# Two-step cross-attention block with layer norms and a gated recurrent feed-forward

A Trainium2 kernel in raw Bass, and a series of changes to it. Each change is traced through the code, then its result is given.

The kernel handles four slabs of 512 rows (two row groups times two steps). For each slab it computes attention scores against 77 keys, a softmax with its row maximum, the attended values, a residual with layer norm, four gate and head products, and a tanh output. The tensor queue does matmuls and transposes into eight PSUM banks, the scalar queue does exponentials, tanh and the high halves of split operands, the vector queue does statistics, normalisation and low halves, and the gpsimd queue does reciprocal roots and weight low halves. Slab 0 is worked in two parts of two tiles, and the gate products cycle through the four `p_ring` banks, which setup steps and slabs 0 and 1 also borrow. All order between queues comes from explicit counting semaphores, so each reuse of a PSUM bank rests on a wait that covers its last reader.

## The inputs

The reference program's inputs, by name, type and shape:

~~~text
x: float32 [2, 1024, 256]
ctx_1024: float32 [2, 77, 256]
L0_xattn_W: float32 [256, 256]
L0_xattn_b: float32 [256]
L0_ffn_wf: float32 [256, 256]
L0_ffn_uf: float32 [256, 256]
L0_ffn_bf: float32 [256]
L0_ffn_wi: float32 [256, 256]
L0_ffn_ui: float32 [256, 256]
L0_ffn_bi: float32 [256]
L0_ffn_wc: float32 [256, 256]
L0_ffn_uc: float32 [256, 256]
L0_ffn_bc: float32 [256]
L0_ffn_wo: float32 [256, 256]
L0_ffn_uo: float32 [256, 256]
L0_ffn_bo: float32 [256]
L0_ffn_in_c: float32 [256]
~~~

## The kernel

This version passes the check below.

~~~python
from contextlib import ExitStack
import concourse.bass as bass
from concourse import mybir
F32 = mybir.dt.float32
F32R = mybir.dt.float32r
ALU = mybir.AluOpType
ACT = mybir.ActivationFunctionType
AX = mybir.AxisListType
P = 128
STEPS, ROWS, D = 2, 1024, 256
KEYS = 77
KC = D // P
GROUPS = 2
SLAB = ROWS // GROUPS
TILES = SLAB // P
SLABS = GROUPS * STEPS
EPS = 1e-5
GATES = 3
HEAD = 3
IDLE = 32
RING = 4
CW_COLS = D + STEPS * KEYS
V_GATE, V_ATTN, V_C0, V_COUNT = 0, GATES * KC, GATES * KC + KC, GATES * KC + 2 * KC
def build(nc, x, xT, vec_cw, wT, uT, bo, out):
    with ExitStack() as ctx:
        def sb(name, shape, dt=F32):
            return ctx.enter_context(nc.sbuf_tensor(name, shape, dt))
        def psum(name):
            return ctx.enter_context(nc.psum_tensor(name, [P, 512], F32))
        def sem(name):
            return ctx.enter_context(nc.semaphore(name))
        X = sb("X", [P, SLABS, TILES, D])
        XT = sb("XT", [P, 2, KC, SLAB])
        vec_CW = sb("vec_CW", [P, V_COUNT + KC * CW_COLS])
        vec = vec_CW[:, 0:V_COUNT]
        CW = vec_CW[:, V_COUNT:].rearrange("p (k c) -> p k c", k=KC)
        W = sb("W", [P, KC, HEAD + 1, D])
        U = sb("U", [P, KC, HEAD + 1, D])
        W_hi = sb("W_hi", [P, KC, HEAD + 1, D], F32R)
        W_lo = sb("W_lo", [P, KC, HEAD + 1, D], F32R)
        U_hi = sb("U_hi", [P, KC, HEAD + 1, D], F32R)
        U_lo = sb("U_lo", [P, KC, HEAD + 1, D], F32R)
        bo_all = sb("bo_all", [P, D])
        ident = sb("ident", [P, P])
        mean_w = sb("mean_w", [P, P])
        neg_half = sb("neg_half", [P, TILES])
        T_T = sb("T_T", [P, KC, STEPS * KEYS])
        Tc_T = sb("Tc_T", [P, KC, STEPS * KEYS])
        w_stats = sb("w_stats", [P, KC, 6])
        w_mean = sb("w_mean", [P, KC, 2])
        W_c = sb("W_c", [P, KC, D])
        b_c = sb("b_c", [P, KC])
        T_rows = sb("T_rows", [KEYS, STEPS, D])
        bias0 = sb("bias0", [P, GATES * KC])
        bias1 = sb("bias1", [P, GATES * KC])
        bias_u = sb("bias_u", [P, GATES * KC])
        st1 = sb("st1", [P, SLABS, TILES, 6])
        mv1 = sb("mv1", [P, SLABS, TILES, 2])
        ve1 = sb("ve1", [P, SLABS, TILES])
        rstd1 = sb("rstd1", [P, SLABS, TILES])
        st2 = sb("st2", [P, SLABS, TILES, 6])
        mv2 = sb("mv2", [P, SLABS, TILES, 2])
        ve2 = sb("ve2", [P, SLABS, TILES])
        rstd2 = sb("rstd2", [P, SLABS, TILES])
        row_max = sb("row_max", [P, SLABS, TILES])
        exp_bias = sb("exp_bias", [P, SLABS, TILES])
        row_sum = sb("row_sum", [P, SLABS, TILES])
        row_rec = sb("row_rec", [P, SLABS, TILES])
        probs = sb("probs", [P, SLABS, TILES, KEYS])
        probs_n = sb("probs_n", [P, SLABS, TILES, KEYS])
        probs_T = sb("probs_T", [KEYS, 2, SLAB])
        H = sb("H", [P, 2, TILES, D])
        HT_hi = sb("HT_hi", [P, SLABS, KC, SLAB], F32R)
        HT_lo = sb("HT_lo", [P, SLABS, KC, SLAB], F32R)
        gate = sb("gate", [P, GATES, KC, SLAB])
        keep = sb("keep", [P, KC, SLAB])
        add = sb("add", [P, KC, SLAB])
        C = sb("C", [P, 2, KC, SLAB])
        C_hi = sb("C_hi", [P, 2, KC, SLAB], F32R)
        C_lo = sb("C_lo", [P, 2, KC, SLAB], F32R)
        head = sb("head", [P, TILES, STEPS, D])
        warm = sb("warm", [P, 1])
        idle = sb("idle", [P, IDLE], mybir.dt.bfloat16)
        p_scores = psum("p_scores")
        p_probsT = psum("p_probsT")
        p_slab = [psum(f"p_slab{k}") for k in range(2)]
        p_ring = [psum(f"p_ring{k}") for k in range(RING)]
        p_head_c = [p_scores, p_probsT, *p_slab]
        p_t = (p_slab[1], p_ring[2])
        p_tc = (p_probsT, p_slab[0])
        p_bmean = p_ring[1]
        def p_score(s, a):
            return p_ring[3] if s == 1 or a == 2 else p_scores
        def p_turn(s, a):
            return p_ring[2] if (s, a) == (0, 2) else p_probsT
        def p_att(s):
            return (p_ring[3], p_ring[2]) if s == 1 else p_slab
        def p_hT(s, a):
            return p_ring[1:3] if (s, a) == (0, 2) else p_slab
        def parts(s):
            return ((0, 2), (2, TILES)) if s == 0 else ((0, TILES),)
        def quarters(s, a, k):
            return KC * (a // 2) + k + 1 if s == 0 else 2 * KC * s + 2 * (k + 1)
        l_bo, l_w, l_u, l_wo, l_uo = (sem(n) for n in ("l_bo", "l_w", "l_u", "l_wo", "l_uo"))
        l_cw = [sem(f"l_cw{k}") for k in range(KC)]
        l_x = {(s, a): sem(f"l_x{s}_{a}") for s in range(SLABS) for a, _ in parts(s)}
        l_xT = {(s, a): sem(f"l_xT{s}_{a}") for s in range(SLABS) for a, _ in parts(s)}
        stored = [sem(f"stored{j}") for j in range(TILES)]
        s_warm = sem("s_warm")
        s_zero = sem("s_zero")
        s_ident = sem("s_ident")
        s_idle = sem("s_idle")
        s_half = sem("s_half")
        s_mean = sem("s_mean")
        s_whi = sem("s_whi")
        s_wlo = sem("s_wlo")
        s_head_hi = sem("s_head_hi")
        s_head_lo = sem("s_head_lo")
        s_uhi = sem("s_uhi")
        s_ulo = sem("s_ulo")
        s_wst = sem("s_wst")
        s_wmean = sem("s_wmean")
        s_bmean = sem("s_bmean")
        s_bc = sem("s_bc")
        s_tps = sem("s_tps")
        s_tT = sem("s_tT")
        s_wc = sem("s_wc")
        s_tcps = sem("s_tcps")
        s_trows = sem("s_trows")
        s_tc = sem("s_tc")
        s_trc = sem("s_trc")
        s_bps = sem("s_bps")
        s_bu = sem("s_bu")
        s_bias = sem("s_bias")
        s_st1, s_mv1, s_ve1, s_rstd1 = (sem(n) for n in ("s_st1", "s_mv1", "s_ve1", "s_rstd1"))
        s_scores = sem("s_scores")
        s_max = sem("s_max")
        s_ebias = sem("s_ebias")
        s_exp = sem("s_exp")
        s_rec = sem("s_rec")
        s_pn = sem("s_pn")
        s_pT = sem("s_pT")
        s_pTc = sem("s_pTc")
        s_att = sem("s_att")
        s_x1 = sem("s_x1")
        s_st2, s_mv2, s_ve2, s_rstd2 = (sem(n) for n in ("s_st2", "s_mv2", "s_ve2", "s_rstd2"))
        s_h = sem("s_h")
        s_hT = sem("s_hT")
        s_hhi = sem("s_hhi")
        s_hlo = sem("s_hlo")
        s_ring = sem("s_ring")
        s_act = sem("s_act")
        s_keep = sem("s_keep")
        s_add = sem("s_add")
        s_c = sem("s_c")
        s_chi = sem("s_chi")
        s_clo = sem("s_clo")
        s_hc = sem("s_hc")
        s_hb = sem("s_hb")
        s_pre = sem("s_pre")
        s_tanh = sem("s_tanh")
        s_y = [sem("s_y_pool"), sem("s_y_dve")]
        first = {("gates", 0, 0): 0, ("gates", 0, 1): 6, ("gates", 1, 0): 12, ("head", 0): 18,
                 ("gates", 1, 1): 22, ("head", 1): 28}
        def taken(n):
            return n + 1 - TILES * sum(first["head", g] < n for g in range(GROUPS))
        def gate_of(i):
            return i // GATES, i % GATES
        block = ctx.enter_context(nc.Block())
        @block.sync
        def _(sp):
            n = V_COUNT + CW_COLS
            sp.dma_start(vec_CW[:, 0:n], vec_cw[:, 0:n]).then_inc(l_cw[0], 16)
            sp.dma_start(vec_CW[:, n:], vec_cw[:, n:]).then_inc(l_cw[1], 16)
            def load_slab(s):
                if s >= 2:
                    sp.wait_ge(s_scores, TILES * (s - 1))
                for a, b in parts(s):
                    g, t = s // STEPS, s % STEPS
                    rows = x[t, g * SLAB:(g + 1) * SLAB, :].rearrange("(p j) d -> p j d", j=TILES)
                    sp.dma_start(X[:, s, a:b], rows[:, a:b]).then_inc(l_x[s, a], 16)
                    sp.dma_start(XT[:, s % 2, :, a * P:b * P], xT[:, s, :, a * P:b * P]).then_inc(l_xT[s, a], 16)
            load_slab(0)
            sp.dma_start(W[:, :, 0:GATES], wT[:, :, 0:GATES]).then_inc(l_w, 16)
            load_slab(1)
            sp.dma_start(U[:, :, 0:GATES], uT[:, :, 0:GATES]).then_inc(l_u, 16)
            load_slab(2)
            sp.dma_start(U[:, :, HEAD], uT[:, :, HEAD]).then_inc(l_uo, 16)
            sp.dma_start(W[:, :, HEAD], wT[:, :, HEAD]).then_inc(l_wo, 16)
            sp.dma_start(bo_all[:], bo.to_broadcast([P, D])).then_inc(l_bo, 16)
            load_slab(3)
            for g in range(GROUPS):
                for j in range(TILES):
                    sp.wait_ge(s_y[j % 2], g * TILES // 2 + j // 2 + 1)
                    rows = out[:, g * SLAB:(g + 1) * SLAB, :].rearrange("t (p j) d -> p j t d", j=TILES)
                    sp.dma_start(rows[:, j], X[:, STEPS * g:STEPS * (g + 1), j]).then_inc(stored[j], 16)
            for j in range(TILES):
                sp.wait_ge(stored[j], 16 * GROUPS)
        @block.gpsimd
        def _(pool):
            nc.gpsimd.memset(ident[:], 0.0).then_inc(s_zero, 1)
            pool.wait_ge(s_zero, 1)
            nc.gpsimd.affine_select(out=ident[:], in_=ident[:], compare_op=ALU.not_equal, fill=1.0, base=0,
                                    pattern=[[-1, P]], channel_multiplier=1).then_inc(s_ident, 1)
            nc.gpsimd.memset(neg_half[:], -0.5).then_inc(s_half, 1)
            pool.wait_ge(s_half, 1)
            def deviation1(s):
                for a, b in parts(s):
                    pool.wait_ge(s_mv1, TILES * s + b)
                    nc.gpsimd.tensor_scalar(ve1[:, s, a:b], mv1[:, s, a:b, 1], EPS, 1.0, ALU.add,
                                            ALU.mult).then_inc(s_ve1, b - a)
                    pool.wait_ge(s_ve1, TILES * s + b)
                    nc.gpsimd.tensor_tensor(rstd1[:, s, a:b], ve1[:, s, a:b], neg_half[:, a:b],
                                            ALU.pow).then_inc(s_rstd1, b - a)
            def deviation2(s):
                for a, b in parts(s):
                    pool.wait_ge(s_mv2, TILES * s + b)
                    nc.gpsimd.tensor_scalar(ve2[:, s, a:b], mv2[:, s, a:b, 1], EPS, 1.0, ALU.add,
                                            ALU.mult).then_inc(s_ve2, b - a)
                    pool.wait_ge(s_ve2, TILES * s + b)
                    nc.gpsimd.tensor_tensor(rstd2[:, s, a:b], ve2[:, s, a:b], neg_half[:, a:b],
                                            ALU.pow).then_inc(s_rstd2, b - a)
            def lo(w_lo, w, w_hi, ready, count, done):
                pool.wait_ge(ready, count)
                nc.gpsimd.tensor_tensor(w_lo, w, w_hi.bitcast(F32), ALU.subtract).then_inc(done, 1)
            def w_lo(k):
                lo(W_lo[:, k, 0:GATES], W[:, k, 0:GATES], W_hi[:, k, 0:GATES], s_whi, k + 1, s_wlo)
            def u_lo(k):
                lo(U_lo[:, k, 0:GATES], U[:, k, 0:GATES], U_hi[:, k, 0:GATES], s_uhi, k + 1, s_ulo)
            def output(g, j):
                pool.wait_ge(s_tanh, TILES * g + j + 1)
                x1 = X[:, STEPS * g:STEPS * (g + 1), j]
                nc.gpsimd.tensor_tensor(x1, head[:, j], x1, ALU.add).then_inc(s_y[j % 2], 1)
            deviation1(0)
            deviation1(1)
            w_lo(0)
            deviation2(0)
            w_lo(1)
            deviation1(2)
            u_lo(0)
            deviation2(1)
            u_lo(1)
            deviation1(3)
            deviation2(2)
            lo(W_lo[:, :, HEAD], W[:, :, HEAD], W_hi[:, :, HEAD], s_head_hi, 1, s_head_lo)
            lo(U_lo[:, :, HEAD], U[:, :, HEAD], U_hi[:, :, HEAD], s_head_hi, 2, s_head_lo)
            deviation2(3)
            for g in range(GROUPS):
                for j in range(0, TILES, 2):
                    output(g, j)
        @block.scalar
        def _(act):
            act.wait_ge(s_warm, 1)
            nc.scalar.activation(warm[:], warm[:], ACT.Exp).then_inc(s_warm, 1)
            def exponentials(s):
                for a, b in parts(s):
                    act.wait_ge(s_ebias, TILES * s + b)
                    for j in range(a, b):
                        e = nc.scalar.activation(probs[:, s, j], p_score(s, a)[:, j * KEYS:(j + 1) * KEYS], ACT.Exp,
                                                 bias=exp_bias[:, s, j:j + 1], scale=rstd1[:, s, j:j + 1],
                                                 accum_out=row_sum[:, s, j:j + 1])
                        e.then_inc(s_exp, 1)
            def probs_T_copy(s):
                if s >= 2:
                    act.wait_ge(s_att, 2 * (s - 1))
                for a, b in parts(s):
                    act.wait_ge(s_pT, TILES * s + b)
                    nc.scalar.copy(probs_T[:, s % 2, a * P:b * P], p_turn(s, a)[0:KEYS, a * P:b * P]).then_inc(s_pTc, b - a)
            def h_hi(s):
                for a, b in parts(s):
                    for k in range(KC):
                        act.wait_ge(s_hT, quarters(s, a, k))
                        nc.scalar.copy(HT_hi[:, s, k, a * P:b * P], p_hT(s, a)[k][:, a * P:b * P]).then_inc(s_hhi, (b - a) // 2)
            def gate_tanh(g, t, i):
                n = first["gates", g, t] + i
                oc, q = gate_of(i)
                act.wait_ge(s_ring, n + 1)
                if (t, i) == (0, 0):
                    act.wait_ge(s_bias, 4)
                if (g, t) != (0, 0):
                    act.wait_ge(s_keep, 4 * g + 2 * t + oc - 1)
                    act.wait_ge(s_add, 4 * g + 2 * t + oc - 1)
                bias = (bias0, bias1)[t]
                c = q * KC + oc
                nc.scalar.activation(gate[:, q, oc], p_ring[n % RING][:], ACT.Tanh, bias=bias[:, c:c + 1],
                                     scale=1.0 if q == 2 else 0.5).then_inc(s_act, 1)
            def c_hi(g, t, oc):
                act.wait_ge(s_c, 4 * g + 2 * t + oc + 1)
                if g == 1 and t == 0:
                    act.wait_ge(s_ring, 12)
                if g == 1 and t == 1:
                    act.wait_ge(s_hc, TILES)
                nc.scalar.mul(C_hi[:, t, oc], C[:, t, oc], 0.5).then_inc(s_chi, 1)
            def head_tanh(g, j):
                act.wait_ge(s_pre, TILES * g + j + 1)
                nc.scalar.activation(head[:, j], head[:, j], ACT.Tanh).then_inc(s_tanh, 1)
            def w_hi(k):
                act.wait_ge(l_w, 16)
                nc.scalar.copy(W_hi[:, k, 0:GATES], W[:, k, 0:GATES]).then_inc(s_whi, 1)
            def u_hi(k):
                act.wait_ge(l_u, 16)
                nc.scalar.copy(U_hi[:, k, 0:GATES], U[:, k, 0:GATES]).then_inc(s_uhi, 1)
            act.wait_ge(s_tps, KC)
            for oc in range(KC):
                nc.scalar.add(T_T[:, oc], p_t[oc][:, 0:STEPS * KEYS], vec[:, V_ATTN + oc:V_ATTN + oc + 1]).then_inc(s_tT, 1)
            act.wait_ge(s_trows, 1)
            nc.scalar.copy(T_rows[:], p_slab[0][0:KEYS, :].rearrange("p (t d) -> p t d", t=STEPS)).then_inc(s_trc, 1)
            exponentials(0)
            probs_T_copy(0)
            w_hi(0)
            w_hi(1)
            exponentials(1)
            h_hi(0)
            probs_T_copy(1)
            u_hi(0)
            u_hi(1)
            gate_tanh(0, 0, 0)
            gate_tanh(0, 0, 1)
            exponentials(2)
            gate_tanh(0, 0, 2)
            h_hi(1)
            gate_tanh(0, 0, 3)
            probs_T_copy(2)
            c_hi(0, 0, 0)
            gate_tanh(0, 0, 4)
            gate_tanh(0, 0, 5)
            c_hi(0, 0, 1)
            act.wait_ge(l_wo, 16)
            nc.scalar.copy(W_hi[:, :, HEAD], W[:, :, HEAD]).then_inc(s_head_hi, 1)
            act.wait_ge(l_uo, 16)
            nc.scalar.copy(U_hi[:, :, HEAD], U[:, :, HEAD]).then_inc(s_head_hi, 1)
            gate_tanh(0, 1, 0)
            exponentials(3)
            gate_tanh(0, 1, 1)
            h_hi(2)
            gate_tanh(0, 1, 2)
            probs_T_copy(3)
            gate_tanh(0, 1, 3)
            c_hi(0, 1, 0)
            gate_tanh(0, 1, 4)
            gate_tanh(0, 1, 5)
            c_hi(0, 1, 1)
            for i in range(4):
                gate_tanh(1, 0, i)
            c_hi(1, 0, 0)
            gate_tanh(1, 0, 4)
            h_hi(3)
            gate_tanh(1, 0, 5)
            c_hi(1, 0, 1)
            for j in range(TILES):
                head_tanh(0, j)
            for i in range(5):
                gate_tanh(1, 1, i)
            c_hi(1, 1, 0)
            gate_tanh(1, 1, 5)
            c_hi(1, 1, 1)
            for j in range(TILES):
                head_tanh(1, j)
        @block.vector
        def _(dve):
            nc.vector.memset(idle[:].bitcast(F32), 0.0).then_inc(s_idle, 1)
            nc.vector.memset(warm[:], 0.0).then_inc(s_warm, 1)
            nc.vector.memset(mean_w[:], 1.0 / D).then_inc(s_mean, 1)
            def stats1(s):
                for a, b in parts(s):
                    dve.wait_ge(l_x[s, a], 16)
                    for j in range(a, b):
                        nc.vector.bn_stats(st1[:, s, j], X[:, s, j]).then_inc(s_st1, 1)
                    for j in range(a, b):
                        dve.wait_ge(s_st1, TILES * s + j + 1)
                        nc.vector.bn_aggr(mv1[:, s, j], st1[:, s, j]).then_inc(s_mv1, 1)
            def score_max(s):
                for a, b in parts(s):
                    dve.wait_ge(s_scores, TILES * s + b)
                    nc.vector.tensor_reduce(row_max[:, s, a:b],
                                            p_score(s, a)[:, a * KEYS:b * KEYS].rearrange("p (j k) -> p j k", j=b - a),
                                            AX.X, ALU.max).then_inc(s_max, b - a)
                    dve.wait_ge(s_max, TILES * s + b)
                    dve.wait_ge(s_rstd1, TILES * s + b)
                    nc.vector.scalar_tensor_tensor(exp_bias[:, s, a:b], row_max[:, s, a:b], -1.0, rstd1[:, s, a:b],
                                                   ALU.mult, ALU.mult).then_inc(s_ebias, b - a)
            def normalise(s):
                for a, b in parts(s):
                    dve.wait_ge(s_exp, TILES * s + b)
                    nc.vector.reciprocal(row_rec[:, s, a:b], row_sum[:, s, a:b]).then_inc(s_rec, b - a)
                    dve.wait_ge(s_rec, TILES * s + b)
                    rec = row_rec[:, s, a:b].unsqueeze(2).to_broadcast([P, b - a, KEYS])
                    nc.vector.tensor_tensor(probs_n[:, s, a:b], probs[:, s, a:b], rec, ALU.mult).then_inc(s_pn, b - a)
            def stats2(s, tiles):
                for j in tiles:
                    dve.wait_ge(s_st2, TILES * s + j + 1)
                    nc.vector.bn_aggr(mv2[:, s, j], st2[:, s, j]).then_inc(s_mv2, 1)
            def residual(s):
                for i in range(2):
                    tiles = (2 * i, 2 * i + 1)
                    dve.wait_ge(s_att, 2 * s + i + 1)
                    nc.vector.scalar_tensor_tensor(X[:, s, 2 * i:2 * i + 2],
                                                   p_att(s)[i][:].rearrange("p (j d) -> p j d", j=2), 0.0,
                                                   X[:, s, 2 * i:2 * i + 2], ALU.max, ALU.add).then_inc(s_x1, 1)
                    dve.wait_ge(s_x1, 2 * s + i + 1)
                    for j in tiles:
                        nc.vector.bn_stats(st2[:, s, j], X[:, s, j]).then_inc(s_st2, 1)
                    if (s, i) == (0, 0):
                        stats2(s, tiles)
                stats2(s, range(2 if s == 0 else 0, TILES))
            def layernorm(s):
                if s >= 2:
                    dve.wait_ge(s_hT, 2 * KC * (s - 1))
                for a, b in parts(s):
                    dve.wait_ge(s_rstd2, TILES * s + b)
                    for j in range(a, b):
                        nc.vector.tensor_scalar(H[:, s % 2, j], X[:, s, j], mv2[:, s, j, 0:1], rstd2[:, s, j:j + 1],
                                                ALU.subtract, ALU.mult).then_inc(s_h, 1)
            def h_lo(s):
                for a, b in parts(s):
                    for k in range(KC):
                        dve.wait_ge(s_hhi, quarters(s, a, k))
                        c = slice(a * P, b * P)
                        nc.vector.tensor_tensor(HT_lo[:, s, k, c], p_hT(s, a)[k][:, c], HT_hi[:, s, k, c].bitcast(F32),
                                                ALU.subtract).then_inc(s_hlo, (b - a) // 2)
            def state(g, t, oc):
                n = first["gates", g, t] + GATES * oc
                done = 4 * g + 2 * t + oc
                dve.wait_ge(s_act, taken(n))
                if done >= 2:
                    dve.wait_ge(s_c, done - 1)
                if t == 0:
                    nc.vector.tensor_scalar(keep[:, oc], gate[:, 0, oc], 1.0, vec[:, V_C0 + oc:V_C0 + oc + 1],
                                            ALU.add, ALU.mult).then_inc(s_keep, 1)
                else:
                    nc.vector.scalar_tensor_tensor(keep[:, oc], gate[:, 0, oc], 1.0, C[:, 0, oc],
                                                   ALU.add, ALU.mult).then_inc(s_keep, 1)
                dve.wait_ge(s_act, taken(n + GATES - 1))
                nc.vector.scalar_tensor_tensor(add[:, oc], gate[:, 1, oc], 1.0, gate[:, 2, oc],
                                               ALU.add, ALU.mult).then_inc(s_add, 1)
                dve.wait_ge(s_keep, done + 1)
                dve.wait_ge(s_add, done + 1)
                if g == 1:
                    dve.wait_ge(s_clo, 2 * t + oc + 1)
                nc.vector.scalar_tensor_tensor(C[:, t, oc], keep[:, oc], (1.0, 0.5)[t], add[:, oc],
                                               ALU.mult, ALU.add).then_inc(s_c, 1)
            def c_lo(g, t, oc):
                dve.wait_ge(s_chi, 4 * g + 2 * t + oc + 1)
                nc.vector.scalar_tensor_tensor(C_lo[:, t, oc], C[:, t, oc], 0.5, C_hi[:, t, oc].bitcast(F32),
                                               ALU.mult, ALU.subtract).then_inc(s_clo, 1)
            def head_bias(g, j):
                if (g, j) == (0, 0):
                    dve.wait_ge(l_bo, 16)
                n = first["head", g] + j
                dve.wait_ge(s_ring, n + 1)
                if g == 1:
                    dve.wait_ge(s_y[j % 2], j // 2 + 1)
                b = bo_all[:].unsqueeze(1).to_broadcast([P, STEPS, D])
                nc.vector.tensor_tensor(head[:, j], p_ring[n % RING][:].rearrange("p (t d) -> p t d", t=STEPS), b,
                                        ALU.add).then_inc(s_hb, 1)
            def head_sum(g, j):
                dve.wait_ge(s_hc, TILES * g + j + 1)
                dve.wait_ge(s_hb, TILES * g + j + 1)
                c = p_head_c[j][:, 0:D].unsqueeze(1).to_broadcast([P, STEPS, D])
                nc.vector.tensor_tensor(head[:, j], head[:, j], c, ALU.add).then_inc(s_pre, 1)
            def output(g, j):
                dve.wait_ge(s_tanh, TILES * g + j + 1)
                x1 = X[:, STEPS * g:STEPS * (g + 1), j]
                nc.vector.tensor_tensor(x1, head[:, j], x1, ALU.add).then_inc(s_y[j % 2], 1)
            for k in range(KC):
                dve.wait_ge(l_cw[k], 16)
                nc.vector.bn_stats(w_stats[:, k], CW[:, k, 0:D]).then_inc(s_wst, 1)
                dve.wait_ge(s_wst, k + 1)
                nc.vector.bn_aggr(w_mean[:, k], w_stats[:, k]).then_inc(s_wmean, 1)
                dve.wait_ge(s_wmean, k + 1)
                nc.vector.tensor_scalar(W_c[:, k], CW[:, k, 0:D], w_mean[:, k, 0:1], None,
                                        ALU.subtract).then_inc(s_wc, 1)
                if k == 0:
                    dve.wait_ge(s_bmean, 1)
                    nc.vector.tensor_tensor(b_c[:], vec[:, V_ATTN:V_ATTN + KC], p_bmean[:, 0:1].to_broadcast([P, KC]),
                                            ALU.subtract).then_inc(s_bc, 1)
            for oc in range(KC):
                dve.wait_ge(s_tcps, oc + 1)
                dve.wait_ge(s_bc, 1)
                nc.vector.tensor_scalar(Tc_T[:, oc], p_tc[oc][:, 0:STEPS * KEYS], b_c[:, oc:oc + 1], None,
                                        ALU.add).then_inc(s_tc, 1)
            stats1(0)
            score_max(0)
            normalise(0)
            stats1(1)
            residual(0)
            score_max(1)
            layernorm(0)
            normalise(1)
            n = 2 * KC
            nc.vector.tensor_scalar(bias1[:, 0:n], vec[:, 0:n], 0.5, None, ALU.mult).then_inc(s_bias, 1)
            nc.vector.tensor_copy(bias1[:, n:], vec[:, n:n + KC]).then_inc(s_bias, 1)
            dve.wait_ge(s_bps, KC)
            nc.vector.tensor_tensor(bias_u[:], p_ring[1][:, 0:GATES * KC], vec[:, 0:GATES * KC], ALU.add).then_inc(s_bu, 1)
            dve.wait_ge(s_bu, 1)
            nc.vector.tensor_scalar(bias0[:, 0:n], bias_u[:, 0:n], 0.5, None, ALU.mult).then_inc(s_bias, 1)
            nc.vector.tensor_copy(bias0[:, n:], bias_u[:, n:]).then_inc(s_bias, 1)
            h_lo(0)
            stats1(2)
            residual(1)
            score_max(2)
            layernorm(1)
            normalise(2)
            stats1(3)
            h_lo(1)
            state(0, 0, 0)
            c_lo(0, 0, 0)
            residual(2)
            state(0, 0, 1)
            c_lo(0, 0, 1)
            layernorm(2)
            score_max(3)
            h_lo(2)
            normalise(3)
            state(0, 1, 0)
            residual(3)
            c_lo(0, 1, 0)
            state(0, 1, 1)
            c_lo(0, 1, 1)
            layernorm(3)
            state(1, 0, 0)
            c_lo(1, 0, 0)
            h_lo(3)
            state(1, 0, 1)
            c_lo(1, 0, 1)
            for g in range(GROUPS):
                if g == 1:
                    for oc in range(KC):
                        state(1, 1, oc)
                        c_lo(1, 1, oc)
                for j in range(TILES - 1):
                    head_bias(g, j)
                for j in range(TILES - 1):
                    head_sum(g, j)
                output(g, 1)
                head_bias(g, TILES - 1)
                head_sum(g, TILES - 1)
                output(g, 3)
        @block.tensor
        def _(pe):
            mm = nc.tensor.matmul
            def scores(s, a, b):
                t = s % STEPS
                pe.wait_ge(l_xT[s, a], 16)
                pe.wait_ge(s_tc, KC)
                if s == 1:
                    pe.wait_ge(s_exp, TILES)
                if s >= 2:
                    pe.wait_ge(s_exp, TILES * (2 * s - 3))
                for j in range(a, b):
                    for k in range(KC):
                        last = mm(p_score(s, a)[:, j * KEYS:(j + 1) * KEYS], XT[:, s % 2, k, j * P:(j + 1) * P],
                                  Tc_T[:, k, t * KEYS:(t + 1) * KEYS], start=(k == 0), stop=(k == KC - 1))
                last.then_inc(s_scores, b - a)
            def probs_turn(s):
                for a, b in parts(s):
                    pe.wait_ge(s_pn, TILES * s + b)
                    if s >= 1:
                        pe.wait_ge(s_pTc, TILES * s)
                    if (s, a) == (0, 2):
                        pe.wait_ge(s_tT, KC)
                    for j in range(a, b):
                        last = nc.tensor.transpose(p_turn(s, a)[0:KEYS, j * P:(j + 1) * P], probs_n[:, s, j], ident[:])
                    last.then_inc(s_pT, b - a)
            def attend(s):
                if s == 0:
                    pe.wait_ge(s_trc, 1)
                if s == 1:
                    pe.wait_ge(s_exp, 2 * TILES)
                if s >= 2:
                    pe.wait_ge(s_hlo, 2 * KC * s)
                for j in range(TILES):
                    if (s, j) == (1, 2):
                        pe.wait_ge(s_hlo, 2 * KC)
                    if j % 2 == 0:
                        pe.wait_ge(s_pTc, TILES * s + (2 if (s, j) == (0, 0) else TILES))
                    a = mm(p_att(s)[j // 2][:, (j % 2) * D:(j % 2 + 1) * D], probs_T[:, s % 2, j * P:(j + 1) * P],
                           T_rows[:, s % STEPS], start=True, stop=True)
                    if j % 2:
                        a.then_inc(s_att, 1)
            def h_turn(s):
                if s == 0:
                    pe.wait_ge(s_x1, 2)
                    pe.wait_ge(s_bu, 1)
                    pe.wait_ge(s_pTc, TILES)
                if s == 1:
                    pe.wait_ge(s_hlo, 2 * KC)
                for a, b in parts(s):
                    pe.wait_ge(s_h, TILES * s + b)
                    for k in range(KC):
                        for j in range(a, b):
                            last = nc.tensor.transpose(p_hT(s, a)[k][:, j * P:(j + 1) * P],
                                                       H[:, s % 2, j, k * P:(k + 1) * P], ident[:])
                        last.then_inc(s_hT, (b - a) // 2)
            def split3(k):
                return ((0, 0), (0, 1), (1, 0))
            def wait_bank(n):
                for g in range(GROUPS):
                    if 0 <= n - RING - first["head", g] < TILES:
                        pe.wait_ge(s_hb, TILES * g + n - RING - first["head", g] + 1)
                        return
                if n >= RING:
                    pe.wait_ge(s_act, taken(n - RING))
            def gate_w(g, t, i):
                oc, q = gate_of(i)
                n = first["gates", g, t] + i
                s = STEPS * g + t
                if n == 0:
                    pe.wait_ge(s_wlo, KC)
                if n in (2, 3):
                    pe.wait_ge(s_x1, 4)
                wait_bank(n)
                for k in range(KC):
                    pe.wait_ge(s_hlo, quarters(s, parts(s)[-1][0], k))
                    for a, b in split3(k):
                        last = mm(p_ring[n % RING][:], (W_hi, W_lo)[a][:, k, q, oc * P:(oc + 1) * P],
                                  (HT_hi, HT_lo)[b][:, s, k], start=(k == 0 and a == b),
                                  stop=(t == 0 and k == KC - 1 and a == 1))
                if t == 0:
                    last.then_inc(s_ring, 1)
            def gate_u(g, i):
                oc, q = gate_of(i)
                n = first["gates", g, 1] + i
                if g == 0 and i == 0:
                    pe.wait_ge(s_ulo, KC)
                for k in range(KC):
                    if i == 0:
                        pe.wait_ge(s_clo, 4 * g + k + 1)
                    for a, b in split3(k):
                        last = mm(p_ring[n % RING][:], (U_hi, U_lo)[a][:, k, q, oc * P:(oc + 1) * P],
                                  (C_hi, C_lo)[b][:, 0, k], start=False, stop=(k == KC - 1 and a == 1))
                last.then_inc(s_ring, 1)
            def head_w(g, j):
                n = first["head", g] + j
                wait_bank(n)
                if (g, j) == (0, 0):
                    pe.wait_ge(s_head_lo, 2)
                for t in range(STEPS):
                    for k in range(KC):
                        for a, b in split3(k):
                            last = mm(p_ring[n % RING][:, t * D:(t + 1) * D],
                                      (HT_hi, HT_lo)[a][:, STEPS * g + t, k, j * P:(j + 1) * P],
                                      (W_hi, W_lo)[b][:, k, HEAD], start=(k == 0 and a == b),
                                      stop=(k == KC - 1 and a == 1))
                last.then_inc(s_ring, 1)
            def head_c_part(g, j):
                if g == 0:
                    pe.wait_ge(*((s_exp, TILES * SLABS), (s_pTc, TILES * SLABS), (s_hlo, 2 * KC * SLABS),
                                 (s_hlo, 2 * KC * SLABS))[j])
                else:
                    pe.wait_ge(s_pre, j + 1)
                for k in range(KC):
                    if j == 0:
                        pe.wait_ge(s_clo, 4 * g + 2 + k + 1)
                    for a, b in split3(k):
                        last = mm(p_head_c[j][:, 0:D], (C_hi, C_lo)[a][:, 1, k, j * P:(j + 1) * P],
                                  (U_hi, U_lo)[b][:, k, HEAD], start=(k == 0 and a == b),
                                  stop=(k == KC - 1 and a == 1))
                last.then_inc(s_hc, 1)
            def keep_warm(n):
                for _ in range(n):
                    mm(p_ring[0][0:IDLE, 0:P], idle[:], idle[:, 0:1].to_broadcast([P, P]), start=True, stop=True)
            def u_c0(oc):
                pe.wait_ge(l_u, 16)
                for q in range(GATES):
                    c = q * KC + oc
                    for k in range(KC):
                        last = mm(p_ring[1][:, c:c + 1], U[:, k, q, oc * P:(oc + 1) * P],
                                  vec[:, V_C0 + k:V_C0 + k + 1], start=(k == 0), stop=(k == KC - 1))
                        keep_warm(2)
                last.then_inc(s_bps, 1)
            pe.wait_ge(s_idle, 1)
            keep_warm(40)
            pe.wait_ge(l_cw[0], 16)
            pe.wait_ge(s_mean, 1)
            for oc in range(KC):
                last = mm(p_bmean[:, 0:1], mean_w[:], vec[:, V_ATTN + oc:V_ATTN + oc + 1], start=(oc == 0),
                          stop=(oc == KC - 1))
            last.then_inc(s_bmean, 1)
            for w, ready, banks, done in ((CW, l_cw, p_t, s_tps), (W_c, None, p_tc, s_tcps)):
                for k in range(KC):
                    if ready:
                        pe.wait_ge(ready[k], 16)
                    else:
                        pe.wait_ge(s_wc, k + 1)
                    for oc in range(KC):
                        last = mm(banks[oc][:, 0:STEPS * KEYS], w[:, k, oc * P:(oc + 1) * P], CW[:, k, D:],
                                  start=(k == 0), stop=(k == KC - 1))
                        if k == KC - 1:
                            last.then_inc(done, 1)
            keep_warm(8)
            scores(0, 0, 2)
            pe.wait_ge(s_ident, 1)
            pe.wait_ge(s_tT, KC)
            for t in range(STEPS):
                for oc in range(KC):
                    last = nc.tensor.transpose(p_slab[0][0:KEYS, t * D + oc * P:t * D + (oc + 1) * P],
                                               T_T[:, oc, t * KEYS:(t + 1) * KEYS], ident[:])
            last.then_inc(s_trows, 1)
            scores(0, 2, TILES)
            keep_warm(20)
            probs_turn(0)
            keep_warm(8)
            attend(0)
            scores(1, 0, TILES)
            u_c0(0)
            scores(2, 0, TILES)
            u_c0(1)
            keep_warm(4)
            h_turn(0)
            probs_turn(1)
            keep_warm(12)
            gate_w(0, 0, 0)
            attend(1)
            gate_w(0, 0, 1)
            gate_w(0, 0, 2)
            gate_w(0, 0, 3)
            h_turn(1)
            probs_turn(2)
            gate_w(0, 0, 4)
            gate_w(0, 0, 5)
            attend(2)
            for i in range(4):
                gate_w(0, 1, i)
            scores(3, 0, TILES)
            gate_u(0, 0)
            gate_u(0, 1)
            gate_w(0, 1, 4)
            h_turn(2)
            gate_u(0, 2)
            gate_w(0, 1, 5)
            probs_turn(3)
            gate_u(0, 3)
            attend(3)
            gate_u(0, 4)
            gate_u(0, 5)
            for i in range(5):
                gate_w(1, 0, i)
            h_turn(3)
            gate_w(1, 0, 5)
            for g in range(GROUPS):
                if g == 1:
                    for i in range(4):
                        gate_w(1, 1, i)
                    gate_u(1, 0)
                    gate_u(1, 1)
                    gate_w(1, 1, 4)
                    gate_u(1, 2)
                    gate_w(1, 1, 5)
                    for i in range(3, 6):
                        gate_u(1, i)
                for j in range(TILES - 1):
                    head_w(g, j)
                for j in range(TILES - 1):
                    head_c_part(g, j)
                head_w(g, TILES - 1)
                head_c_part(g, TILES - 1)
def kernel(**inputs):
    import numpy as np
    import concourse.bacc as bacc
    from concourse.bass_utils import run_bass_kernel_spmd
    def rows(name):
        return np.asarray(inputs[name])
    def chunks(a):
        return a.reshape(KC, P, -1).transpose(1, 0, 2)
    x = rows("x")
    xT = x.reshape(STEPS, GROUPS, P, TILES, KC, P).transpose(5, 1, 0, 4, 3, 2).reshape(P, SLABS, KC, SLAB)
    wT = np.stack([chunks(rows("L0_ffn_" + n).T) for n in ("wf", "wi", "wc", "wo")], axis=2)
    uT = np.stack([chunks(rows("L0_ffn_" + n).T) for n in ("uf", "ui", "uc", "uo")], axis=2)
    vecs = np.concatenate([rows(n).reshape(KC, P).T for n in
                           ("L0_ffn_bf", "L0_ffn_bi", "L0_ffn_bc", "L0_xattn_b", "L0_ffn_in_c")], axis=1)
    w_ctx = np.concatenate([chunks(rows("L0_xattn_W").T), chunks(rows("ctx_1024").reshape(-1, D).T)], axis=2)
    vec_cw = np.concatenate([vecs, w_ctx.reshape(P, -1)], axis=1)
    arrays = {"x": x, "xT": xT, "vec_cw": vec_cw, "wT": wT, "uT": uT,
              "bo": rows("L0_ffn_bo").reshape(1, D)}
    arrays = {n: np.ascontiguousarray(a) for n, a in arrays.items()}
    nc = bacc.Bacc("TRN2", target_bir_lowering=False, num_devices=1)
    aps = {n: nc.dram_tensor(n, a.shape, F32, kind="ExternalInput").ap() for n, a in arrays.items()}
    out = nc.dram_tensor("out", x.shape, F32, kind="ExternalOutput").ap()
    build(nc, out=out, **aps)
    r = run_bass_kernel_spmd(nc, [arrays], core_ids=[0])
    return r.results[0]["out"]
~~~

## The check

Each version is built for the chip and then run in the instruction-level simulator with its race detector on. The run must end, and the outputs must be finite and agree with the reference within bounds. A version can fail by a data race (a PSUM bank conflict among them), a semaphore race, a deadlock, NaN or inf, wrong values, a read of memory that it has not written, or a refusal by the build. The simulator fills memory that was never written with NaN and refuses most reads of bytes that still belong to an earlier tile.

## Change 1, to the kernel above

~~~diff
--- before.py
+++ after.py
@@ -88,15 +88,13 @@
         p_head_c = [p_scores, p_probsT, *p_slab]
         p_t = (p_slab[1], p_ring[2])
         p_tc = (p_probsT, p_slab[0])
-        p_bmean = p_ring[1]
-        def p_score(s, a):
-            return p_ring[3] if s == 1 or a == 2 else p_scores
+        p_bmean = p_ring[3]
+        def p_score(s):
+            return p_ring[3] if s == 1 else p_scores
         def p_turn(s, a):
             return p_ring[2] if (s, a) == (0, 2) else p_probsT
         def p_att(s):
-            return (p_ring[3], p_ring[2]) if s == 1 else p_slab
-        def p_hT(s, a):
-            return p_ring[1:3] if (s, a) == (0, 2) else p_slab
+            return p_ring[2:4] if s == 1 else p_slab
         def parts(s):
             return ((0, 2), (2, TILES)) if s == 0 else ((0, TILES),)
         def quarters(s, a, k):
@@ -256,7 +254,7 @@
                 for a, b in parts(s):
                     act.wait_ge(s_ebias, TILES * s + b)
                     for j in range(a, b):
-                        e = nc.scalar.activation(probs[:, s, j], p_score(s, a)[:, j * KEYS:(j + 1) * KEYS], ACT.Exp,
+                        e = nc.scalar.activation(probs[:, s, j], p_score(s)[:, j * KEYS:(j + 1) * KEYS], ACT.Exp,
                                                  bias=exp_bias[:, s, j:j + 1], scale=rstd1[:, s, j:j + 1],
                                                  accum_out=row_sum[:, s, j:j + 1])
                         e.then_inc(s_exp, 1)
@@ -270,7 +268,7 @@
                 for a, b in parts(s):
                     for k in range(KC):
                         act.wait_ge(s_hT, quarters(s, a, k))
-                        nc.scalar.copy(HT_hi[:, s, k, a * P:b * P], p_hT(s, a)[k][:, a * P:b * P]).then_inc(s_hhi, (b - a) // 2)
+                        nc.scalar.copy(HT_hi[:, s, k, a * P:b * P], p_slab[k][:, a * P:b * P]).then_inc(s_hhi, (b - a) // 2)
             def gate_tanh(g, t, i):
                 n = first["gates", g, t] + i
                 oc, q = gate_of(i)
@@ -373,7 +371,7 @@
                 for a, b in parts(s):
                     dve.wait_ge(s_scores, TILES * s + b)
                     nc.vector.tensor_reduce(row_max[:, s, a:b],
-                                            p_score(s, a)[:, a * KEYS:b * KEYS].rearrange("p (j k) -> p j k", j=b - a),
+                                            p_score(s)[:, a * KEYS:b * KEYS].rearrange("p (j k) -> p j k", j=b - a),
                                             AX.X, ALU.max).then_inc(s_max, b - a)
                     dve.wait_ge(s_max, TILES * s + b)
                     dve.wait_ge(s_rstd1, TILES * s + b)
@@ -416,7 +414,7 @@
                     for k in range(KC):
                         dve.wait_ge(s_hhi, quarters(s, a, k))
                         c = slice(a * P, b * P)
-                        nc.vector.tensor_tensor(HT_lo[:, s, k, c], p_hT(s, a)[k][:, c], HT_hi[:, s, k, c].bitcast(F32),
+                        nc.vector.tensor_tensor(HT_lo[:, s, k, c], p_slab[k][:, c], HT_hi[:, s, k, c].bitcast(F32),
                                                 ALU.subtract).then_inc(s_hlo, (b - a) // 2)
             def state(g, t, oc):
                 n = first["gates", g, t] + GATES * oc
@@ -544,12 +542,12 @@
                 pe.wait_ge(l_xT[s, a], 16)
                 pe.wait_ge(s_tc, KC)
                 if s == 1:
-                    pe.wait_ge(s_exp, TILES)
+                    pe.wait_ge(s_bc, 1)
                 if s >= 2:
                     pe.wait_ge(s_exp, TILES * (2 * s - 3))
                 for j in range(a, b):
                     for k in range(KC):
-                        last = mm(p_score(s, a)[:, j * KEYS:(j + 1) * KEYS], XT[:, s % 2, k, j * P:(j + 1) * P],
+                        last = mm(p_score(s)[:, j * KEYS:(j + 1) * KEYS], XT[:, s % 2, k, j * P:(j + 1) * P],
                                   Tc_T[:, k, t * KEYS:(t + 1) * KEYS], start=(k == 0), stop=(k == KC - 1))
                 last.then_inc(s_scores, b - a)
             def probs_turn(s):
@@ -570,8 +568,6 @@
                 if s >= 2:
                     pe.wait_ge(s_hlo, 2 * KC * s)
                 for j in range(TILES):
-                    if (s, j) == (1, 2):
-                        pe.wait_ge(s_hlo, 2 * KC)
                     if j % 2 == 0:
                         pe.wait_ge(s_pTc, TILES * s + (2 if (s, j) == (0, 0) else TILES))
                     a = mm(p_att(s)[j // 2][:, (j % 2) * D:(j % 2 + 1) * D], probs_T[:, s % 2, j * P:(j + 1) * P],
@@ -581,15 +577,13 @@
             def h_turn(s):
                 if s == 0:
                     pe.wait_ge(s_x1, 2)
-                    pe.wait_ge(s_bu, 1)
-                    pe.wait_ge(s_pTc, TILES)
                 if s == 1:
                     pe.wait_ge(s_hlo, 2 * KC)
                 for a, b in parts(s):
                     pe.wait_ge(s_h, TILES * s + b)
                     for k in range(KC):
                         for j in range(a, b):
-                            last = nc.tensor.transpose(p_hT(s, a)[k][:, j * P:(j + 1) * P],
+                            last = nc.tensor.transpose(p_slab[k][:, j * P:(j + 1) * P],
                                                        H[:, s % 2, j, k * P:(k + 1) * P], ident[:])
                         last.then_inc(s_hT, (b - a) // 2)
             def split3(k):
@@ -607,6 +601,8 @@
                 s = STEPS * g + t
                 if n == 0:
                     pe.wait_ge(s_wlo, KC)
+                if n == 1:
+                    pe.wait_ge(s_bu, 1)
                 if n in (2, 3):
                     pe.wait_ge(s_x1, 4)
                 wait_bank(n)
~~~

The change moves `p_bmean` to `p_ring[3]`, keeps both parts of slab 0 in `p_scores` and `p_slab`, reorders `p_att(1)`, and revises the related waits. Two things are to be checked: whether second-part writes by `scores` and `h_turn` stay apart from first-part reads of the same banks, and whether the remaining waits cover the last reader of `p_ring[1]` to `p_ring[3]` before each rewrite.

`scores(0, 0, 2)` writes columns 0 to 153 of `p_scores` and adds 2 to `s_scores`. `score_max(0)` waits for 2, then its `tensor_reduce` reads those columns. Meanwhile the tensor queue passes `s_ident`, `s_tT` and four transposes, and `scores(0, 2, TILES)` writes columns 154 to 307 of the same bank. Its waits are `l_xT[s, a]` and `s_tc`; neither counts a read of `p_scores`. The reduce is ordered behind the first part only, and the second part is not ordered behind the reduce. The Trainium skill's PSUM page counts such accesses by bank and quadrant, so disjoint columns still collide.

`h_turn(0)` repeats the fault in `p_slab[k]` against `h_hi(0)`, but it stands later in the tensor queue.

The ring waits hold: `s_bc` covers the read of `p_bmean` in `p_ring[3]`, `s_exp` at 8 and `s_pTc` at 8 precede `attend(1)`, `s_bu` precedes `n == 1`, and `s_x1` at 4 precedes `n in (2, 3)`. The vector read and the tensor write of `p_scores` remain unordered.

Verdict: it fails with a data race.

Result: the version failed with a data race.

~~~text
PsumBankConflict: PSUM bank conflict (core 0): DVE READ(p_scores) and the earlier PE WRITE(p_scores) both use PSUM bank 0, partitions 0-31, and nothing orders them: the earlier instruction is PE instruction #70 and engine DVE is only synchronized with PE instructions through #62. Two engines may not access one 2048-byte PSUM bank within the same 32-partition quadrant at the same time, reads included and whether or not their bytes overlap (here partitions 0-127 on PE and 0-127 on DVE): the bank is one single-ported RAM per partition and the hardware does not arbitrate. On trn2 the NEFF runs to completion and NRT reports TRAINIUM_NC_ERROR_TYPE_PSUM_COLLISION (NRT_EXEC_COMPLETED_WITH_ERR, code 1004), a colliding read can return corrupted data and a colliding Activation or DVE write is mostly dropped; measured for every pairing of a PE write, an Activation read or write and a DVE read or write in one block, clean across quadrants and across banks. Order the two with a semaphore wait, or put them on different banks. (neuron-cc's scheduler fences such pairs, in a pass concourse does not run; Tile serializes the accesses to each PSUM bank.)
[cut]
~~~

## Change 2, to the kernel above

~~~diff
--- before.py
+++ after.py
@@ -470,10 +470,9 @@
                 dve.wait_ge(s_wmean, k + 1)
                 nc.vector.tensor_scalar(W_c[:, k], CW[:, k, 0:D], w_mean[:, k, 0:1], None,
                                         ALU.subtract).then_inc(s_wc, 1)
-                if k == 0:
-                    dve.wait_ge(s_bmean, 1)
-                    nc.vector.tensor_tensor(b_c[:], vec[:, V_ATTN:V_ATTN + KC], p_bmean[:, 0:1].to_broadcast([P, KC]),
-                                            ALU.subtract).then_inc(s_bc, 1)
+            dve.wait_ge(s_bmean, 1)
+            nc.vector.tensor_tensor(b_c[:], vec[:, V_ATTN:V_ATTN + KC], p_bmean[:, 0:1].to_broadcast([P, KC]),
+                                    ALU.subtract).then_inc(s_bc, 1)
             for oc in range(KC):
                 dve.wait_ge(s_tcps, oc + 1)
                 dve.wait_ge(s_bc, 1)
~~~

The change moves the wait on `s_bmean` and the computation of `b_c` out of the `k` loop, so that they follow both `W_c` subtractions. Two things are to be checked: whether `p_bmean` is still read before `u_c0` writes to `p_ring[1]`, and whether the waits on `s_bmean`, `s_wc`, `s_tcps` and `s_bc` can all be met in the new order.

`p_bmean` is `p_ring[1]`: the tensor queue writes its column 0 and raises `s_bmean` to 1, and `u_c0(0)` is the next writer of that bank. The products between them go to `p_t`, `p_tc`, `p_ring[0]`, `p_ring[3]` and other banks. Ahead of `u_c0(0)` stands `scores(0, 0, 2)` with `pe.wait_ge(s_tc, KC)`, a count of 2. Each `s_tc` increment comes from a `Tc_T` instruction behind `dve.wait_ge(s_bc, 1)`, and `s_bc` rises only when the `b_c` subtraction completes. The read of `p_bmean` is therefore over before `u_c0` starts.

For the waits, the tensor queue needs `s_idle`, `l_cw[0]` and `s_mean` before it raises `s_bmean`; the two vector signals come from memsets at the top. The vector loop needs only `l_cw[k]` and its own `s_wst` and `s_wmean`, so `s_wc` reaches 2 without `s_bmean`. The second weight pass takes `s_wc` at 1 and 2 and raises `s_tcps` to 2. `s_bc` comes from an instruction ahead of its wait on the same queue. No wait depends on something queued behind itself.

Verdict: it passes the check.

Result: the version passed the check.

## Change 3, to the kernel above

~~~diff
--- before.py
+++ after.py
@@ -566,7 +566,7 @@
                 if s == 0:
                     pe.wait_ge(s_trc, 1)
                 if s == 1:
-                    pe.wait_ge(s_exp, 2 * TILES)
+                    pe.wait_ge(s_exp, TILES)
                 if s >= 2:
                     pe.wait_ge(s_hlo, 2 * KC * s)
                 for j in range(TILES):
@@ -606,6 +606,7 @@
                 n = first["gates", g, t] + i
                 s = STEPS * g + t
                 if n == 0:
+                    pe.wait_ge(s_exp, 2 * TILES)
                     pe.wait_ge(s_wlo, KC)
                 if n in (2, 3):
                     pe.wait_ge(s_x1, 4)
~~~

The change lowers the `s_exp` count that `attend(1)` waits for to `TILES`, and places the wait for `2 * TILES` in `gate_w` at `n == 0`. Two things are to be checked: whether `exponentials(1)` has finished reading `p_ring[3]` before `attend(1)` writes it, and whether `s_exp` can reach `2 * TILES` while the tensor queue stands at `gate_w(0, 0, 0)`.

`scores(1, 0, TILES)` puts its scores in `p_ring[3]`; `score_max(1)` and the four activations of `exponentials(1)` read them, and these activations carry `s_exp` from 4 to 8. `attend(1)` writes the same bank through `p_att(1)[0]`. On the tensor queue `gate_w(0, 0, 0)` stands directly before `attend(1)`, and there `n` is 0, so `pe.wait_ge(s_exp, 2 * TILES)` is passed first. The Trainium skill's PSUM page states that MATMULs start and complete in program order. The write therefore follows the fourth activation, and `score_max(1)` is earlier still, since the activations wait for its `s_ebias` at 8.

As for reaching 8, the tensor queue has already passed `probs_turn(1)`, which waits for `s_pn` at `TILES * s + b` = 8. `normalise(1)` supplies that count after its own `dve.wait_ge(s_exp, TILES * s + b)`, again 8. Its suppliers, `attend(0)` for `residual(0)` and `scores(1, 0, TILES)` for `score_max(1)`, are queued earlier. The new wait is thus met when the queue arrives at it.

Verdict: it passes the check.

Result: the version passed the check.
